# A change to a kernel

A Trainium2 kernel in raw Bass. Each change is traced through the code before it is run; then its result is given, and at the end why.

## The inputs

From the reference program:

~~~python
kernel_name = 'mk_decoder_preln_d4_seqx_r8_040d6f'
~~~

The reference program's inputs, by name, type and shape:

~~~text
x: float32 [8, 128, 128]
ctx_1024: float32 [8, 128, 128]
mask_BxS2_bf1: bool [8, 128]
L0_attn_ln_w: float32 [128]
L0_attn_ln_b: float32 [128]
L0_attn_W_in: float32 [128, 512]
L0_attn_conv_w: float32 [256, 1, 4]
L0_attn_conv_b: float32 [256]
L0_attn_W_xproj: float32 [256, 136]
L0_attn_W_dt: float32 [8, 256]
L0_attn_b_dt: float32 [256]
L0_attn_A_log: float32 [256, 64]
L0_attn_D: float32 [256]
L0_attn_W_out: float32 [256, 128]
L0_xattn_W_q: float32 [128, 128]
L0_xattn_W_kv: float32 [128, 256]
L0_xattn_W_c: float32 [128, 128]
L0_ffn_gate_weight: float32 [8, 128]
L0_ffn_w_gate: float32 [8, 64, 128]
L0_ffn_w_up: float32 [8, 64, 128]
L0_ffn_w_down: float32 [8, 128, 64]
L0_ffn_ws_gate: float32 [128, 128]
L0_ffn_ws_up: float32 [128, 128]
L0_ffn_ws_down: float32 [128, 128]
L1_attn_qkv_w: float32 [384, 128]
L1_attn_qkv_b: float32 [384]
L1_attn_proj_w: float32 [128, 128]
L1_attn_proj_b: float32 [128]
L1_attn_rel_pos_emb: float32 [255, 128]
L1_xattn_W: float32 [128, 256]
L1_xattn_b: float32 [128]
L1_ffn_Wg: float32 [128, 16]
L1_ffn_bg: float32 [16]
L1_ffn_bias: float32 [16]
L1_ffn_W1: float32 [16, 128, 256]
L1_ffn_b1: float32 [16, 256]
L1_ffn_W2: float32 [16, 256, 128]
L1_ffn_b2: float32 [16, 128]
L2_attn_wq: float32 [128, 128]
L2_attn_wk: float32 [128, 32]
L2_attn_wv: float32 [128, 32]
L2_attn_wo: float32 [128, 128]
L2_xattn_w_sim: float32 [384]
L2_xattn_b_sim: float32 [1]
L2_xattn_W_qv: float32 [512, 128]
L2_xattn_b_qv: float32 [128]
L2_ffn_ln1_w: float32 [128]
L2_ffn_ln1_b: float32 [128]
L2_ffn_ln2_w: float32 [128]
L2_ffn_ln2_b: float32 [128]
L2_ffn_Wqkv: float32 [128, 384]
L2_ffn_bqkv: float32 [384]
L2_ffn_Wo: float32 [128, 128]
L2_ffn_bo: float32 [128]
L2_ffn_gate_W: float32 [128, 8]
L2_ffn_fc1_w: float32 [8, 512, 128]
L2_ffn_fc1_b: float32 [8, 512]
L2_ffn_fc2_w: float32 [8, 128, 512]
L2_ffn_fc2_b: float32 [8, 128]
L3_attn_W_attn: float32 [128, 256]
L3_attn_b_attn: float32 [256]
L3_attn_W_k2: float32 [128, 128]
L3_attn_b_k2: float32 [128]
L3_attn_W_proj: float32 [128, 128]
L3_attn_b_proj: float32 [128]
L3_xattn_Wq: float32 [128, 128]
L3_xattn_bq: float32 [128]
L3_xattn_Wk: float32 [128, 128]
L3_xattn_bk: float32 [128]
L3_xattn_Wv: float32 [128, 128]
L3_xattn_bv: float32 [128]
L3_xattn_Wo: float32 [128, 128]
L3_xattn_bo: float32 [128]
L3_ffn_shared_up: float32 [512, 128]
L3_ffn_shared_gate: float32 [512, 128]
L3_ffn_shared_down: float32 [128, 512]
L3_ffn_routed_up: float32 [7, 512, 128]
L3_ffn_routed_gate: float32 [7, 512, 128]
L3_ffn_routed_down: float32 [7, 128, 512]
L3_ffn_router_w: float32 [7, 128]
~~~

## The kernel

This version passes the check below. Parts that the changes do not touch are left out, as marked.

~~~python
from contextlib import ExitStack
import numpy as np
import concourse.bass as bass
from concourse import mybir
F32 = mybir.dt.float32
BF16 = mybir.dt.bfloat16
U8 = mybir.dt.uint8
U32 = mybir.dt.uint32
I32 = mybir.dt.int32
ACT = mybir.ActivationFunctionType
ALU = mybir.AluOpType
AX = mybir.AxisListType
B, S, D = 8, 128, 128
T = B * S
HALF = 512
H, DH = 16, 8
HG = 4
NG = H // HG
EPS = 1e-5
NEG = -1.0e30
BIG = float(2 ** 30)
INNER, STATE, RANK, TAPS = 256, 64, 8, 4
IC = INNER // 128
FREQ = S // 2 + 1
PAIRS, QUADS = 64, 16
ROW = D + 2
BLOCKS = {"L1f": 31, "L2f": 23, "L3f": 22}
class Steps:
    def __init__(self, sem):
        self.sem, self.n, self.i, self.k = sem, 0, None, 0
    def inc(self, instruction):
        instruction.then_inc(self.sem, 1)
        if self.i is None:
            self.n += 1
            return self.n
        self.k += 1
        return self.i * self.per + (self.n + self.k)
    def done(self, engine, instruction):
        engine.wait_ge(self.sem, self.inc(instruction))
# ... lines 40 to 47 left out
        self.sem, self.n, self.base = sem, 0, 0
# ... lines 49 to 54 left out
    def __init__(self, sem, depth, spare=0):
        self.sem, self.depth, self.spare = sem, depth, spare
# ... lines 57 to 62 left out
    table, at = {}, 0
# ... lines 64 to 86 left out
ROWS = [("L1a_bv", D), ("L1a_bo", D), ("L1x_b", D), ("L1f_bg", 16), ("L1f_bias", 16), ("L2x_b", D), ("L2x_bsim", 1),
        ("L2f_bv", D), ("L2f_bo", D), ("L3a_bo", D),
        ("L3x_bq", D), ("L3x_bk", D), ("L3x_bv", D), ("L3x_bo", D)]
# ... lines 90 to 101 stand in the diff
        self.XN = sb("XN", [S, B, D])
        self.XNT = sb("XNT", [D, T])
        self.CT = sb("CT", [D, T])
# ... lines 105 to 126 stand in the diff
        self.loaded_small = sem("loaded_small")
        self.stored = sem("stored")
        self.pe_steps, self.act_steps = Steps(sem("pe_steps")), Steps(sem("act_steps"))
        self.dve_steps, self.pool_steps = Steps(sem("dve_steps")), Steps(sem("pool_steps"))
        self.stats_ready, self.rstd_ready = sem("stats_ready"), sem("rstd_ready")
        self.normed, self.turned = sem("normed"), sem("turned")
        self.kh_ready, self.scored, self.maxed = (sem(n) for n in ("kh_ready", "scored", "maxed"))
# ... lines 134 to 144 left out
        self.added = Ring(sem("added"), 8)
        self.n_expert = self.n_unit = self.n_hunit = self.n_b2 = self.n_turn = 0
        self.logits_done, self.route_exped = sem("logits_done"), sem("route_exped")
# ... lines 148 to 155 stand in the diff
        self.tallies[name].base = self.tallies[name].n
        return self.tallies[name]
    def load_table(self, act, func):
        self.act_steps.done(act, self.nc.scalar.activation(self.scratch[:], self.neghalf[:, 0:1], func))
    def w(self, name, rows=slice(0, 128)):
        for table, pack in ((MAMBA_AT, self.mamba_pack), (SMALL_AT, self.small_pack)):
            if name in table:
                at, n = table[name]
                return pack[rows, at:at + n]
        raise KeyError(name)
    def row(self, name):
        at, n = ROWS_AT[name]
        return self.row_pack[:, at:at + n]
def bcast_mid(ap, n):
    return ap.unsqueeze(1).to_broadcast([ap.shape[0], n, ap.shape[1]])
def bcast_last(ap, n):
    return ap.unsqueeze(2).to_broadcast([ap.shape[0], ap.shape[1], n])
# ... lines 173 to 175 left out
def start_stage(nc, m):
    d = m.dram
    with nc.Block() as block:
        @block.sync
# ... lines 180 to 189 stand in the diff
            nc.gpsimd.memset(m.neghalf[:], -0.5)
        @block.tensor
# ... lines 192 to 197 left out
                act.sem_inc(ring.sem, ring.start)
        @block.vector
# ... lines 200 to 209 stand in the diff
def norm_stage(nc, m, src, dst, weight=None, bias=None):
    with ExitStack() as ctx:
        norm = Norm(nc, m, ctx, src, dst, weight, bias)
        norm.emit(ctx.enter_context(nc.Block()))
class Norm:
    def __init__(self, nc, m, ctx, src, dst, weight=None, bias=None):
# ... lines 216 to 218 left out
        self.stats = ctx.enter_context(nc.sbuf_tensor(f"stats{n}", [S, B, 6], F32))
        self.mv = ctx.enter_context(nc.sbuf_tensor(f"mv{n}", [S, B, 2], F32))
        self.ve = ctx.enter_context(nc.sbuf_tensor(f"ve{n}", [S, B], F32))
        self.rstd = ctx.enter_context(nc.sbuf_tensor(f"rstd{n}", [S, B], F32))
        self.ps = ctx.enter_context(nc.psum_tensor(f"norm_ps{n}", [D, T], F32))
    def emit(self, block, complete=None):
        nc, m, n, src, dst, ps = self.nc, self.m, self.n, self.src, self.dst, self.ps
        stats, mv, ve, rstd, weight, bias = self.stats, self.mv, self.ve, self.rstd, self.weight, self.bias
        HB = B // 2
# ... lines 228 to 239 left out
        def _(dve):
            for half in range(2):
# ... lines 242 to 246 left out
                dve.wait_ge(m.dve_steps.sem, v)
                for b in batches:
                    v = m.dve_steps.inc(nc.vector.bn_aggr(mv[:, b, :], stats[:, b, :]))
                dve.wait_ge(m.dve_steps.sem, v)
# ... lines 251 to 313 left out
def attention_inputs(nc, m, parts, v_source=None, v_weight=None, v_bias=None, turn=None, fresh=False):
# ... lines 315 to 317 left out
    with ExitStack() as ctx:
# ... lines 319 to 358 left out
        def _(dve):
            if turn:
                for u, (j, half) in enumerate(units):
# ... lines 362 to 365 left out
                    nc.vector.tensor_tensor(swapped[u][:], product[1], turn[1](half), ALU.mult).then_inc(m.evac, 1)
# ... lines 367 to 393 left out
def attend(nc, m, QT, KT, O, bias, beside=None):
# ... lines 395 to 397 left out
    UNITS = B * NG
    with ExitStack() as ctx:
        sb = lambda name, shape, dt=F32: ctx.enter_context(nc.sbuf_tensor(f"{name}_a{call}", shape, dt))
# ... lines 401 to 421 left out
        def _(pe):
# ... lines 423 to 427 left out
            def score(u):
                g, b = u % NG, u // NG
                rows = slice(32 * g, 32 * g + 32)
# ... lines 431 to 434 left out
            def turn(u):
# ... lines 436 to 450 left out
            def turn_back(b):
                pe.wait_ge(m.po_copied, B0 + b + 1)
                if b >= 1:
                    pe.wait_ge(m.out_done, B0 + b)
                for g in range(NG):
                    t = nc.tensor.transpose(back[:, g, :], POs[b % 2][:, g, :], ident)
                t.then_inc(m.turned_back, 1)
# ... lines 458 to 512 left out
        def _(act):
# ... lines 514 to 521 left out
            def evacuate(b):
# ... lines 523 to 525 left out
                nc.scalar.activation(POs[b % 2][:], PO[:], ACT.Copy).then_inc(m.po_copied, 1)
# ... lines 527 to 533 left out
def out_project(nc, m, O, weight, bias_row=None, bias_times=1.0, target=None, norm=None):
    Y = m.X if target is None else target
    n = m.n_tail
    m.n_tail += 1
    with ExitStack() as ctx:
        OT = ctx.enter_context(nc.sbuf_tensor(f"OT{n}", [D, T], F32))
        ps = ctx.enter_context(nc.psum_tensor(f"tail_t{n}", [D, T], F32))
        py = ctx.enter_context(nc.psum_tensor(f"tail_y{n}", [S, B, D], F32))
# ... lines 542 to 560 left out
        def _(act):
            for half in range(2):
                act.wait_ge(m.proj, base_p + half + 1)
                nc.scalar.activation(OT[:, halves[half]], ps[:, halves[half]], ACT.Copy).then_inc(m.evac, 1)
        @block.vector
        def _(dve):
            if bias_row is not None:
                m.dve_steps.done(dve, nc.vector.scalar_tensor_tensor(
                    out=Y[:], in0=bcast_mid(bias_row, B), scalar=bias_times, in1=Y[:], op0=ALU.mult, op1=ALU.add))
        def add(dve, half):
            dve.wait_ge(m.proj, base_p + 3 + half)
            bs = slice(4 * half, 4 * half + 4)
            return m.dve_steps.sem, m.dve_steps.inc(
                nc.vector.tensor_tensor(Y[:, bs, :], Y[:, bs, :], py[:, bs, :], ALU.add))
        norm.emit(block, add)
class EarlyWork:
    def __init__(self, nc, m, ctx, ps):
        self.nc, self.m, self.ps = nc, m, ps[0:H, 0:2 * S]
        self.table = ctx.enter_context(nc.sbuf_tensor("table", [128, 2, H], F32))
        self.tableT = ctx.enter_context(nc.sbuf_tensor("tableT", [H, 2 * S], F32))
        self.mask = m.O[:].rearrange("p b d -> p (b d)")
    def emit(self, block):
# ... lines 583 to 592 stand in the diff
            sp.dma_start(m.pos_bias[:], bass.AP(tab.tensor, tab.offset, [[1, S], [2 * S, H], [1, S]])
                         ).then_inc(m.bias_loaded, 16)
            for layer in ("L1f", "L2f", "L3f"):
                slots = m.dram[f"slots_{layer}"]
# ... lines 597 to 603 stand in the diff
        def _(pe):
            pe.wait_ge(summed, 1)
            for c in range(2):
                t = nc.tensor.transpose(ps[:, c * 128:(c + 1) * 128], table[:, c, :], m.w("ident"))
            t.then_inc(turned, 1)
# ... lines 609 to 628 stand in the diff
            for out, name in ((m.causalb, "causal"), (m.strictb, "strict"), (m.flipb, "flip")):
                nc.gpsimd.tensor_copy(out[:], m.w(name))
            nc.gpsimd.tensor_scalar(m.not_earlierb[:], m.w("causal"), 0.0, -1.0, ALU.is_gt, ALU.add)
def add_products(nc, m, terms, bias_row=None):
    with ExitStack() as ctx:
        py = ctx.enter_context(nc.psum_tensor(f"sum_y{m.n_proj}", [S, B, D], F32))
# ... lines 635 to 646 left out
        def _(dve):
            if bias_row is not None:
                m.dve_steps.done(dve, nc.vector.tensor_tensor(m.X[:], m.X[:], bcast_mid(bias_row, B), ALU.add))
        def add(dve, half):
            dve.wait_ge(m.proj, base + half + 1)
            bs = slice(4 * half, 4 * half + 4)
            return m.dve_steps.sem, m.dve_steps.inc(
                nc.vector.tensor_tensor(m.X[:, bs, :], m.X[:, bs, :], py[:, bs, :], ALU.add))
        norm.emit(block, add)
def mamba_stage(nc, m):
    norm_stage(nc, m, m.X, m.XN)
# ... lines 658 to 682 stand in the diff
         c_done, c_copied, delta_done, delta_copied, low_ready, e_ready, w_ready, ln_ready, delta_ready,
         du_ready) = (m.sem(f"mamba_{n}") for n in (
# ... lines 685 to 689 left out
        W_in, W_dt = m.w("W_in"), m.w("W_dt", slice(0, RANK))
        W_x = m.w("W_xproj").rearrange("p (c n) -> p c n", c=IC)
        cols = [slice(0, HALF), slice(HALF, T)]
        HB = B // 2
# ... lines 694 to 696 left out
        def _(sp):
            for h in halves:
                sp.wait_ge(du_ready, h + 1)
                for c in range(IC):
                    rows = m.dram["du_rows"][h * HB:(h + 1) * HB, c, :, :].rearrange("b r t -> r b t")
                    sp.dma_start(rows, du[:, c, cols[h]].rearrange("r (b t) -> r b t", b=HB)).then_inc(du_stored[h], 16)
# ... lines 703 to 730 left out
        def _(act):
            nc.scalar.activation(A[:].rearrange("p c n -> p (c n)"), m.w("A_log"), ACT.Exp).then_inc(a_ready, 1)
            for h in halves:
                for c in range(IC):
                    act.wait_ge(x_done, h * IC + c + 1)
                    nc.scalar.activation(padded[c][:, h * HB:(h + 1) * HB, TAPS - 1:],
                                         Xp[c][:].rearrange("p (b s) -> p b s", b=HB), ACT.Copy).then_inc(x_copied, 1)
            for h in halves:
                for c in range(IC):
                    act.wait_ge(g_done, h * IC + c + 1)
                    nc.scalar.activation(gate[:, c, cols[h]], Gp[c][:], ACT.Silu).then_inc(g_copied, 1)
            def silu(h):
                act.wait_ge(conv_done, (h + 1) * IC)
                nc.scalar.activation(u[:, :, cols[h]], conv[:, :, cols[h]], ACT.Silu).then_inc(u_ready, 1)
            silu(0)
            for h in halves:
                act.wait_ge(dt_done, h + 1)
                nc.scalar.activation(dt_low[:, cols[h]], DTp[:], ACT.Copy).then_inc(dt_copied, 1)
# ... lines 749 to 751 left out
                nc.scalar.activation(B2[:, cols[h]], Xp[0][:], ACT.Copy).then_inc(b_copied, 1)
                act.wait_ge(c_done, h + 1)
                nc.scalar.activation(C2[:, cols[h]], Xp[1][:], ACT.Copy).then_inc(c_copied, 1)
# ... lines 755 to 758 left out
            for h in halves:
                act.wait_ge(low_ready, h + 1)
                nc.scalar.activation(e[:, :, cols[h]], low[:, :, cols[h]], ACT.Exp).then_inc(e_ready, 1)
            for h in halves:
                act.wait_ge(w_ready, h + 1)
                nc.scalar.activation(ln_w[:, :, cols[h]], w[:, :, cols[h]], ACT.Ln).then_inc(ln_ready, 1)
        @block.vector
        def _(dve):
# ... lines 767 to 805 left out
            for h in halves:
# ... lines 807 to 810 left out
                nc.vector.tensor_tensor(at(du, h), at(delta, h), at(u, h), ALU.mult).then_inc(du_ready, 1)
        @block.gpsimd
        def _(pool):
            for c in range(IC):
                nc.gpsimd.memset(padded[c][:, :, 0:TAPS - 1], 0.0).then_inc(pads_ready, 1)
# ... lines 816 to 822 left out
def mamba_output(nc, m, gate, y):
    W_out = m.w("W_out").rearrange("p (c n) -> p c n", c=IC)
    with ExitStack() as ctx:
        py = ctx.enter_context(nc.psum_tensor("mamba_y", [S, B, D], F32))
        norm = Norm(nc, m, ctx, m.X, m.XN)
        early = EarlyWork(nc, m, ctx, norm.ps)
        gated = m.sem("mamba_gated")
        block = ctx.enter_context(nc.Block())
        base = m.n_proj
        m.n_proj += 2
        @block.vector
        def _(dve):
            for half in range(2):
                at = slice(half * HALF, (half + 1) * HALF)
                for c in range(IC):
                    nc.vector.tensor_tensor(y[:, c, at], y[:, c, at], gate[:, c, at], ALU.mult).then_inc(gated, 1)
        @block.tensor
        def _(pe):
            for b in range(B):
                if b % 4 == 0:
                    pe.wait_ge(gated, 2 * (b // 4 + 1))
                for c in range(IC):
                    t = nc.tensor.matmul(py[:, b, :], y[:, c, b * S:(b + 1) * S], W_out[:, c, :], start=(c == 0),
                                         stop=(c == IC - 1))
                if b % 4 == 3:
                    t.then_inc(m.proj, 1)
        early.emit(block)
        def add(dve, half):
            dve.wait_ge(m.proj, base + half + 1)
            bs = slice(4 * half, 4 * half + 4)
# ... lines 853 to 873 stand in the diff
            m.sem(f"scan_{n}") for n in ("multiplied", "decayed", "fed", "scanned", "c_placed", "summed",
                                         "sum_copied", "sum_turned", "y_copied", "zeroed"))
        place = lambda k: (k // (2 * PER), k // PER % 2, k % PER // 4, k % 4)
        block = ctx.enter_context(nc.Block())
        @block.sync
        def _(sp):
            rows = m.dram["du_rows"]
            for k in range(TILES):
                b, c, side, q = place(k)
                if k % (TILES // 2) == 0:
                    sp.wait_ge(du_stored[k // (TILES // 2)], 16 * IC)
                if k >= R:
                    sp.wait_ge(scanned, k - R + 1)
                first = ((b * IC + c) * 128 + 64 * side + 8 * q) * S
                for j in range(2):
# ... lines 889 to 896 stand in the diff
                b = place(k)[0]
                pool.wait_ge(spread_loaded[k % R], 32 * (k // R + 1))
                x = ring[k % R].rearrange("p s i t -> p (s i) t")
                nc.gpsimd.tensor_tensor(x, x, bcast_mid(B2[:, b * S:(b + 1) * S], PER), ALU.mult).then_inc(fed, 1)
        @block.tensor
        def _(pe):
            def multiply(k):
                b, c, side, q = place(k)
                if k >= DEEP:
                    pe.wait_ge(scanned, k - DEEP + 1)
                else:
                    pe.wait_ge(zeroed, DEEP)
                for i in range(4):
                    for s in range(2):
                        g = 2 * side + s
                        strip = slice(32 * g, 32 * g + 32)
                        t = nc.tensor.matmul(
                            decay[k % DEEP][:, s, i, 1:S],
# ... lines 915 to 961 stand in the diff
                    window = bass.AP(first.tensor, first.offset, [first.ap[0], [16 * 32, 8], [34, 16]])
# ... lines 963 to 1001 stand in the diff
class Route:
    def __init__(self, nc, m, ctx, E, weight, kind, comb, rows=(), onehot=None, ps=None):
        self.nc, self.m, self.E, self.weight, self.kind, self.comb, self.rows = nc, m, E, weight, kind, comb, rows
# ... lines 1005 to 1008 left out
        sb = lambda name, shape, dt=F32: ctx.enter_context(nc.sbuf_tensor(f"{name}_r{n}", shape, dt))
# ... lines 1010 to 1012 left out
        self.ps = ps if ps is not None else ctx.enter_context(nc.psum_tensor(f"logits{n}", [S, B, EP], F32))
    def emit(self, block):
# ... lines 1015 to 1084 left out
        def _(act):
# ... lines 1086 to 1088 left out
            elif kind == "softmax_all":
                act.wait_ge(m.dve_steps.sem, v["shifted"])
                t = nc.scalar.activation(val[:, :, 0:E], val[:, :, 0:E], ACT.Exp)
            else:
                act.wait_ge(m.dve_steps.sem, v["second"])
                t = nc.scalar.activation(tmp[:], tmp[:], ACT.Exp)
            t.then_inc(m.route_exped, 1)
def sparse_stage(nc, m, layer, routed, FC, kind, func, weights, source, rows=(), b2=None, gated=False, last=False,
                 residual=None, affine=None):
    E, EP = routed, 16 if routed > 8 else 8
# ... lines 1099 to 1112 left out
    with ExitStack() as ctx:
        sb = lambda name, shape, dt=F32: ctx.enter_context(nc.sbuf_tensor(f"{name}_s{call}", shape, dt))
        bank = lambda name: ctx.enter_context(nc.psum_tensor(f"{name}_s{call}", [128, HALF], F32))
        sem = lambda name: m.tally(name)
        onehot = sb("onehot", [S, EP, 16], BF16)
        seen, place, count = sb("seen", [S, N]), sb("place", [S, EP, 16]), sb("count", [S, EP, 16])
        blocks, ends, first = sb("blocks", [S, EP]), sb("ends", [S, EP]), sb("first", [S, EP])
        slot, slot_i = sb("slot", [S, 16]), sb("slot_i", [S, 16], I32)
        past, expert, expert_i = sb("past", [1, NB, EP]), sb("expert", [1, NB]), sb("expert_i", [1, NB], I32)
        dead = [m.mamba_pack[:, 128:], m.small_pack[:, SMALL_AT["L0x_q"][0]:SMALL_AT[f"{layer}_router"][0]]]
        W = [space[:, i * WIDTH:(i + 1) * WIDTH] for space in dead for i in range(space.shape[1] // WIDTH)]
        W += [sb(f"W{i}", [128, WIDTH])[:] for i in range(2)]
        DEEP = len(W)
# ... lines 1126 to 1131 left out
        Y = [bank(f"Y{i}") for i in range(2)]
# ... lines 1133 to 1138 left out
        else:
            comb, part, combT = sb("comb", [S, B, EP]), sb("part", [S, B, EP]), sb("combT", [EP, T])
# ... lines 1141 to 1149 left out
        w_loaded = [sem(f"w_loaded{i}_") for i in range(DEEP)]
# ... lines 1151 to 1169 left out
        def _(sp):
            def fetch(j):
                e = sp.value_load(expert_i[0:1, j:j + 1], min_val=0, max_val=E - 1)
                if j >= DEEP:
                    sp.wait_ge(downed.sem, downed.at(j - DEEP + 1))
                sp.dma_start(W[j % DEEP], weights[bass.ds(e, 1)].squeeze(0)).then_inc(w_loaded[j % DEEP].sem, w_loaded[j % DEEP].by(16))
            if gated:
                sp.dma_start(shared[:], weights[E]).then_inc(shared_loaded.sem, shared_loaded.by(16))
            sp.wait_ge(listed.sem, listed.at(1))
            for j in range(min(DEEP, NB)):
                fetch(j)
            sp.wait_ge(scattered.sem, scattered.at(16 * 16))
            for q, js in enumerate(GROUPS):
                rows = slots[js[0] * 128:(js[-1] + 1) * 128, :].rearrange("(j p) d -> p j d", p=128)
                sp.dma_start(xs[:, js[0]:js[-1] + 1, :], rows).then_inc(slots_loaded[q].sem, slots_loaded[q].by(16))
            for j in range(DEEP, NB):
                fetch(j)
            sp.wait_ge(returned.sem, returned.at(16 * NB))
            for half in range(2):
                for k in range(2):
                    rows = m.dram["results"][k * T + half * HALF:k * T + (half + 1) * HALF, :]
                    sp.dma_start(back[:, k, halves[half], :], rows.rearrange("(b t) d -> t b d", t=S)
                                 ).then_inc(brought[half].sem, brought[half].by(16))
            if last:
                for half in range(2):
                    sp.wait_ge(combined.sem, combined.at(half + 1))
                    sp.dma_start(m.dram["out"][:, halves[half], :], m.X[:, halves[half], :]).then_inc(m.stored, 16)
# ... lines 1197 to 1216 left out
        def _(pe):
            def turn(q):
# ... lines 1219 to 1225 left out
            def up(j):
                u = BESIDE + j
                pe.wait_ge(w_loaded[j % DEEP].sem, w_loaded[j % DEEP].at(16 * (j // DEEP + 1)))
# ... lines 1229 to 1308 left out
        def _(act):
            for k in range(2):
                nc.scalar.activation(rows_out[:, k, :, 0:D], source[:], ACT.Copy).then_inc(copied_out.sem, copied_out.by(1))
# ... lines 1312 to 1332 left out
        def _(dve):
# ... lines 1334 to 1352 left out
            nc.vector.tensor_copy(slot_i[:], slot[:]).then_inc(placed.sem, placed.by(1))
# ... lines 1354 to 1357 left out
            def gate(u, out):
# ... lines 1359 to 1386 left out
            else:
# ... lines 1388 to 1391 left out
                nc.vector.tensor_tensor(comb[:], comb[:], part[:], ALU.add).then_inc(comb_ready.sem, comb_ready.by(1))
# ... lines 1393 to 1421 left out
def ffn0_stage(nc, m):
# ... lines 1423 to 1426 left out
    with ExitStack() as ctx:
        sb = lambda name, shape, dt=F32: ctx.enter_context(nc.sbuf_tensor(f"{name}_f0", shape, dt))
# ... lines 1429 to 1431 left out
        at = lambda c: slice(c * 128, (c + 1) * 128)
        hid_ready, spread_done, spread_used = (m.sem(n) for n in ("f0_hidden", "f0_spread", "f0_spread_used"))
        with ExitStack() as inner:
# ... lines 1435 to 1446 left out
            def _(pe):
                for u, (c, half) in enumerate(units):
# ... lines 1449 to 1453 left out
                    if u == 5:
                        pe.wait_ge(m.dve_steps.sem, route.comb_value)
# ... lines 1456 to 1467 left out
            def _(act):
                for u, (c, half) in enumerate(units):
                    act.wait_ge(m.proj, base_p + u + 1)
                    nc.scalar.activation(hid[:, c, cols(half)], G[u % 2][:], ACT.Silu)
                    nc.scalar.activation(up[:, c, cols(half)], U[u % 2][:], ACT.Copy).then_inc(m.evac, 1)
# ... lines 1473 to 1493 left out
def cross_attention0(nc, m):
    m.V = m.sb("V", [S, B, H, 32])
    m.pos_parts = [m.sb(f"pos_part{k}", [S, H, S], BF16) for k in range(3)]
    with ExitStack() as ctx:
        sb = lambda name, shape, dt=F32: ctx.enter_context(nc.sbuf_tensor(f"{name}_x0", shape, dt))
# ... lines 1499 to 1505 left out
        def split_bias(pool, k):
# ... lines 1507 to 1510 left out
            elif k < 4:
                part = m.pos_parts[k - 1]
# ... lines 1513 to 1520 left out
        sb = lambda name, shape, dt=F32: ctx.enter_context(nc.sbuf_tensor(f"{name}_a1", shape, dt))
# ... lines 1522 to 1531 left out
def ffn1_stage(nc, m):
    sparse_stage(nc, m, "L1f", 16, 2, "softmax_two", ACT.Relu, m.dram["L1f_w"], m.XN,
                 rows=(m.row("L1f_bg"), m.row("L1f_bias")), b2=m.w("L1f_b2", slice(0, 16)))
def attention2(nc, m):
    with ExitStack() as ctx:
        sb = lambda name, shape, dt=F32: ctx.enter_context(nc.sbuf_tensor(f"{name}_a2", shape, dt))
        QT, KT = sb("QT", [D, T]), sb("KT", [D, T])
        attention_inputs(nc, m, [(QT, m.XNT, m.w("L2a_q"), m.w("L2a_qs")), (KT, m.XNT, m.w("L2a_k"), m.w("L2a_ks"))],
                         m.XNT, m.w("L2a_v"),
                         turn=[lambda half, t=t: bcast_mid(m.w(t), B // 2) for t in ("rope2c", "rope2s")])
        attend(nc, m, QT, KT, m.O, bias=m.causal)
    out_project(nc, m, m.O, m.w("L2a_o"))
def bidirectional2(nc, m):
    with ExitStack() as outer:
        sb = lambda name, shape, dt=F32: outer.enter_context(nc.sbuf_tensor(f"{name}_x2", shape, dt))
# ... lines 1547 to 1553 left out
        with ExitStack() as ctx:
            sim = ctx.enter_context(nc.psum_tensor("sim", [S, B, S], F32))
            small = ctx.enter_context(nc.psum_tensor("small_x2", [S, 256], F32))
# ... lines 1557 to 1560 left out
            with nc.Block() as block:
# ... lines 1562 to 1582 left out
                def _(pe):
# ... lines 1584 to 1592 left out
                    nc.tensor.transpose(small[0:B, 128:256], best[:], m.w("ident")).then_inc(m.proj, 2)
# ... lines 1594 to 1599 left out
        with ExitStack() as ctx:
            pt = ctx.enter_context(nc.psum_tensor("pt_x2", [S, T], F32))
            hat = ctx.enter_context(nc.psum_tensor("hat", [D, T], F32))
            small = ctx.enter_context(nc.psum_tensor("small2", [S, 256], F32))
# ... lines 1604 to 1606 left out
            with nc.Block() as block:
                @block.tensor
                def _(pe):
                    nc.tensor.transpose(small[:, 0:B], batt[:], m.w("ident", slice(0, B))[:, 0:B]).then_inc(m.proj, 1)
# ... lines 1611 to 1627 left out
                def _(act):
                    act.wait_ge(m.proj, base_p + 1)
                    nc.scalar.activation(battT[:], small[:, 0:B], ACT.Copy).then_inc(m.evac, 1)
                    for half in range(2):
                        act.wait_ge(m.proj, base_p + 2 + half)
                        nc.scalar.activation(PTs[:, halves[half]], pt[:, halves[half]], ACT.Copy).then_inc(m.evac, 1)
                    for half in range(2):
                        act.wait_ge(m.proj, base_p + 5 + half)
                        nc.scalar.activation(F2[:, halves[half]], hat[:, halves[half]], ACT.Copy).then_inc(m.evac, 1)
# ... lines 1637 to 1652 left out
        sb = lambda name, shape, dt=F32: ctx.enter_context(nc.sbuf_tensor(f"{name}_b2", shape, dt))
# ... lines 1654 to 1663 left out
        sb = lambda name, shape, dt=F32: ctx.enter_context(nc.sbuf_tensor(f"{name}_a3", shape, dt))
# ... lines 1665 to 1697 left out
        sb = lambda name, shape, dt=F32: outer.enter_context(nc.sbuf_tensor(f"{name}_x3", shape, dt))
# ... lines 1699 to 1764 left out
def autocorrelation_inputs(nc, m, transforms):
    with ExitStack() as ctx:
# ... lines 1767 to 1807 left out
        def _(act):
            for u, (k, w, x, half) in enumerate(units):
                act.wait_ge(m.proj, base_p + u + 1)
                nc.scalar.activation(transforms[k][:, cols(half)], pt[u % 4][:], ACT.Copy).then_inc(m.evac, 1)
# ... lines 1812 to 1833 left out
def pack(table, total, arrays, rows=128):
    out = np.zeros((rows, total), np.float32)
    for name, (at, n) in table.items():
# ... lines 1837 to 1846 left out
    row, at = 32 * g + 8 * q + 4 * j + r, 64 * j + 32 * (g // 2) + 8 * q + 4 * (g % 2) + r
# ... lines 1848 to 1935 left out
def big_arrays(i):
# ... lines 1937 to 1939 left out
    rel = np.zeros((2 * S, D), np.float32)
# ... lines 1941 to 1949 left out
    gate, up, down = (np.concatenate([i[f"L3_ffn_routed_{n}"], i[f"L3_ffn_shared_{n}"][None]]).transpose(0, 2, 1)
# ... lines 1951 to 1955 left out
def kernel(**inputs):
# ... lines 1957 to 1970 left out
    dram = {name: nc.dram_tensor(name, list(v.shape), mybir.dt.from_np(v.dtype), kind="ExternalInput").ap()
            for name, v in arrays.items()}
    dram["rel_table"] = nc.dram_tensor("rel_table", [H, 2 * S], F32, kind="Internal").ap()
    dram["du_rows"] = nc.dram_tensor("du_rows", [B, IC, 128, S], F32, kind="Internal").ap()
    for layer, blocks in BLOCKS.items():
        dram[f"slots_{layer}"] = nc.dram_tensor(f"slots_{layer}", [blocks * 128, ROW], F32, kind="Internal").ap()
    dram["results"] = nc.dram_tensor("results", [2 * T + max(BLOCKS.values()) * 128, D], F32, kind="Internal").ap()
    dram["out"] = nc.dram_tensor("out", [S, B, D], F32, kind="ExternalOutput").ap()
# ... lines 1979 to 1981 left out
~~~

## The check

Each version is built for the chip and then run in the instruction-level simulator with its race detector on. The run must end, and the outputs must be finite and agree with the reference within bounds. A version can fail by a data race, a semaphore race, a deadlock, NaN or inf, wrong values, a read of memory that it has not written, or a refusal by the build. The simulator fills memory that was never written with NaN and refuses most reads of bytes that still belong to an earlier tile.

## Change 1, to the kernel above

~~~diff
--- before.py
+++ after.py
@@ -90,12 +90,16 @@
 MAMBA_AT, MAMBA_N = layout(MAMBA)
 SMALL_AT, SMALL_N = layout(SMALL)
 ROWS_AT, ROWS_N = layout(ROWS)
+AREA = 8 * B * S
+SMALL_SPACE = -(-max(SMALL_N, AREA) // 8) * 8
 class Model:
     def __init__(self, nc, ctx, dram):
         self.nc, self.dram = nc, dram
         self.n_norm = self.n_attn = self.n_tail = self.n_moe = self.n_route = 0
         def sb(name, shape, dt=F32):
             return ctx.enter_context(nc.sbuf_tensor(name, shape, dt))
+        def sb_above(name, shape, dt=F32):
+            return ctx.enter_context(nc.sbuf_tensor(name, shape, dt, side="right"))
         def sem(name):
             return ctx.enter_context(nc.semaphore(name))
         self.X = sb("X", [S, B, D])
@@ -105,22 +109,15 @@
         self.CTOK = sb("CTOK", [S, B, D])
         self.O = sb("O", [S, B, D])
         self.mamba_pack = sb("mamba_pack", [128, MAMBA_N])
-        self.small_pack = sb("small_pack", [128, SMALL_N])
-        self.row_pack = sb("row_pack", [128, ROWS_N])
         self.neghalf, self.scratch = sb("neghalf", [S, B]), sb("scratch", [S, 1])
         self.identb = sb("identb", [128, 128], BF16)
-        self.causalb, self.strictb = sb("causalb", [S, S], BF16), sb("strictb", [S, S], BF16)
-        self.flipb = sb("flipb", [S, S], BF16)
         self.causal = lambda g, b: [(self.identb[:], bcast_mid(self.causalb[:], HG))]
         self.strict = lambda g, b: [(self.identb[:], bcast_mid(self.strictb[:], HG))]
         self.onesb, self.not_earlierb = sb("onesb", [S, S], BF16), sb("not_earlierb", [S, S], BF16)
-        self.run_on = sb("run_on", [128, 17 * 16])
         self.slots_set = sem("slots_set")
-        self.rel = sb("rel", [128, 2, D])
         self.pos_bias = sb("pos_bias", [S, H, S])
         self.mask8 = sb("mask8", [128, T], U8)
         self.masked_cos, self.masked_sin = sb("masked_cos", [D, B, S]), sb("masked_sin", [D, B, S])
-        self.q_mask, self.k_mask = sb("q_mask", [128, T], BF16), sb("k_mask", [128, T], BF16)
         self.bias_loaded = sem("bias_loaded")
         self.ctx_mean = sb("ctx_mean", [D, B])
         self.loaded_x, self.loaded_mamba, self.loaded_rest = sem("loaded_x"), sem("loaded_mamba"), sem("loaded_rest")
@@ -148,8 +145,17 @@
         self.comb_turned, self.comb_copied, self.b2_done = sem("comb_turned"), sem("comb_copied"), sem("b2_done")
         self.rings = {"tensor": [self.up_done, self.y_done], "vector": [self.h_done, self.added],
                       "scalar": [self.act_done]}
-        self.sb, self.sem = sb, sem
+        self.sb, self.sb_above, self.sem = sb, sb_above, sem
+        self.small_pack = None
         self.tallies = {}
+    def allocate_above(self):
+        sb = self.sb_above
+        self.small_pack = sb("small_pack", [128, SMALL_SPACE])
+        self.row_pack, self.rel = sb("row_pack", [128, ROWS_N]), sb("rel", [128, 2, D])
+        self.q_mask, self.k_mask = sb("q_mask", [128, T], BF16), sb("k_mask", [128, T], BF16)
+        self.causalb, self.strictb = sb("causalb", [S, S], BF16), sb("strictb", [S, S], BF16)
+        self.flipb = sb("flipb", [S, S], BF16)
+        self.run_on = sb("run_on", [128, 17 * 16])
     def tally(self, name):
         if name not in self.tallies:
             self.tallies[name] = Tally(self.sem(f"moe_{name}"))
@@ -180,10 +186,6 @@
         def _(sp):
             sp.dma_start(m.X[:], d["x"]).then_inc(m.loaded_x, 16)
             sp.dma_start(m.mamba_pack[:], d["mamba"]).then_inc(m.loaded_mamba, 16)
-            sp.dma_start(m.row_pack[:], d["rows"].to_broadcast([128, ROWS_N])).then_inc(m.loaded_rest, 16)
-            sp.dma_start(m.CT[:], d["ctx_feat"]).then_inc(m.loaded_rest, 16)
-            sp.dma_start(m.CTOK[:], d["ctx_tok"]).then_inc(m.loaded_rest, 16)
-            sp.dma_start(m.rel[:], d["rel_pos"]).then_inc(m.loaded_rest, 16)
             sp.dma_start(m.mask8[:], d["mask"].to_broadcast([128, T])).then_inc(m.loaded_rest, 16)
         @block.gpsimd
         def _(pool):
@@ -200,10 +202,6 @@
         def _(dve):
             for ring in m.rings["vector"]:
                 dve.sem_inc(ring.sem, ring.start)
-            m.dve_steps.inc(nc.vector.memset(m.q_mask[:], 0.0))
-            m.dve_steps.done(dve, nc.vector.memset(m.k_mask[:], 0.0))
-            nc.vector.memset(m.q_mask[32:33, :], 1.0)
-            nc.vector.memset(m.k_mask[32:33, :], BIG)
             dve.wait_ge(m.loaded_x, 16)
             dve.wait_ge(m.loaded_mamba, 16)
             nc.vector.tensor_copy(m.identb[:], m.w("ident"))
@@ -583,10 +581,13 @@
         nc, m, table, tableT, mask, ps = self.nc, self.m, self.table, self.tableT, self.mask, self.ps
         summed, turned, copied, stored = (m.sem(n) for n in ("table_summed", "table_turned", "table_copied",
                                                              "table_stored"))
-        widened = m.sem("mask_widened")
+        widened, masks_set = m.sem("mask_widened"), m.sem("masks_set")
         tab = m.dram["rel_table"]
         @block.sync
         def _(sp):
+            sp.wait_ge(m.loaded_rest, 16)
+            sp.dma_start(m.rel[:], m.dram["rel_pos"]).then_inc(m.loaded_rest, 16)
+            sp.dma_start(m.row_pack[:], m.dram["rows"].to_broadcast([128, ROWS_N])).then_inc(m.loaded_rest, 16)
             sp.wait_ge(copied, 1)
             sp.dma_start(tab, tableT[:]).then_inc(stored, 16)
             sp.wait_ge(stored, 16)
@@ -597,7 +598,7 @@
                 sp.dma_start(slots, m.dram["slots"][0:slots.shape[0], :]).then_inc(m.slots_set, 16)
         @block.vector
         def _(dve):
-            dve.wait_ge(m.loaded_rest, 80)
+            dve.wait_ge(m.loaded_rest, 48)
             nc.vector.tensor_reduce(table[:], m.rel[:].rearrange("p c (h d) -> p c h d", h=H), AX.X,
                                     ALU.add).then_inc(summed, 1)
         @block.tensor
@@ -609,20 +610,27 @@
             pe.wait_ge(copied, 1)
         @block.scalar
         def _(act):
-            act.wait_ge(m.loaded_rest, 80)
+            act.wait_ge(m.loaded_rest, 16)
             nc.scalar.activation(mask, m.mask8[:], ACT.Copy).then_inc(widened, 1)
             act.wait_ge(widened, 1)
+            act.wait_ge(masks_set, 2)
             nc.scalar.activation(m.q_mask[0:1, :], mask[0:1, :], ACT.Copy)
             nc.scalar.activation(m.k_mask[0:1, :], mask[0:1, :], ACT.Copy, scale=-BIG)
             act.wait_ge(turned, 1)
             nc.scalar.activation(tableT[:], ps, ACT.Copy).then_inc(copied, 1)
         @block.gpsimd
         def _(pool):
+            for at in (m.q_mask, m.k_mask):
+                m.pool_steps.inc(nc.gpsimd.memset(at[:], 0.0))
             nc.gpsimd.memset(m.onesb[:], 1.0)
             m.pool_steps.done(pool, nc.gpsimd.memset(m.run_on[:], 1.0))
-            nc.gpsimd.memset(m.run_on[:, 0:16 * 16].rearrange("p (e g) -> p e g", g=16)[:, :, 0], 0.0)
+            m.pool_steps.done(pool, nc.gpsimd.memset(m.run_on[:, 0:16 * 16].rearrange("p (e g) -> p e g", g=16)[:, :, 0], 0.0))
+            nc.gpsimd.memset(m.q_mask[32:33, :], 1.0).then_inc(masks_set, 1)
+            pool.wait_ge(masks_set, 1)
+            nc.gpsimd.memset(m.k_mask[32:33, :], BIG).then_inc(masks_set, 1)
+            pool.wait_ge(masks_set, 2)
             pool.wait_ge(widened, 1)
-            pool.wait_ge(m.loaded_small, 16)
+            pool.wait_ge(m.loaded_small, 48)
             view = mask.rearrange("p (b s) -> p b s", b=B)
             for out, name in ((m.masked_cos, "rope0c"), (m.masked_sin, "rope0s")):
                 nc.gpsimd.tensor_tensor(out[:], view, bcast_mid(m.w(name), B), ALU.mult)
@@ -658,25 +666,29 @@
     norm_stage(nc, m, m.XN, m.O, m.w("ln_w"), m.w("ln_b"))
     with ExitStack() as outer:
         sb = lambda name, shape, dt=F32: outer.enter_context(nc.sbuf_tensor(name, shape, dt))
-        u, gate, delta, du = (sb(name, [128, IC, T]) for name in ("u", "gate", "delta", "du"))
-        A = sb("A", [128, IC, STATE])
+        u, gate, delta = (sb(name, [128, IC, T]) for name in ("u", "gate", "delta"))
         A_pairs = sb("A_pairs", [128, IC, QUADS, 2, STATE])
         D_order = sb("D_order", [128, IC, 128])
-        B2, C2 = sb("B2", [128, T]), sb("C2", [128, T])
+        B2, C2 = m.CT, m.CTOK[:].rearrange("p b d -> p (b d)")
         Cz = sb("Cz", [128, S, 32])
         du_stored = [m.sem(f"du_stored{h}") for h in range(2)]
-        mamba_inputs(nc, m, u, gate, delta, du, A, A_pairs, D_order, B2, C2, Cz, du_stored)
-        scan_block(nc, m, u, delta, du, A_pairs, D_order, B2, C2, Cz, du_stored)
-        mamba_output(nc, m, gate, du)
-def mamba_inputs(nc, m, u, gate, delta, du, A, A_pairs, D_order, B2, C2, Cz, du_stored):
+        with ExitStack() as scan:
+            space = scan.enter_context(nc.sbuf_tensor("states", [128, 2 * AREA + SMALL_SPACE], F32, side="right"))
+            du = space[:, 2 * AREA + SMALL_SPACE - IC * T:].rearrange("p (c t) -> p c t", c=IC)
+            mamba_inputs(nc, m, u, gate, delta, du, space, A_pairs, D_order, B2, C2, Cz, du_stored)
+            scan_block(nc, m, u, delta, space, A_pairs, D_order, B2, C2, Cz, du_stored)
+        m.allocate_above()
+        mamba_output(nc, m, gate, u)
+def mamba_inputs(nc, m, u, gate, delta, du, space, A_pairs, D_order, B2, C2, Cz, du_stored):
     with ExitStack() as ctx:
         sb = lambda name, shape, dt=F32: ctx.enter_context(nc.sbuf_tensor(name, shape, dt))
         ps = lambda name, rows=128: ctx.enter_context(nc.psum_tensor(name, [rows, HALF], F32))
-        padded = [sb(f"padded{c}", [128, B, S + TAPS - 1]) for c in range(IC)]
-        conv = sb("conv", [128, IC, T])
-        dt_low = sb("dt_low", [RANK, T])
-        low, e, w, ln_w = (m.small_pack[:, k * IC * T:(k + 1) * IC * T].rearrange("p (c t) -> p c t", c=IC)
-                           for k in range(4))
+        A = space[:, 6 * IC * T:6 * IC * T + IC * STATE].rearrange("p (c n) -> p c n", c=IC)
+        padded = [space[:, 2 * AREA + c * B * (S + TAPS - 1):2 * AREA + (c + 1) * B * (S + TAPS - 1)].rearrange(
+            "p (b s) -> p b s", b=B) for c in range(IC)]
+        low, e, w, ln_w, conv = (space[:, k * IC * T:(k + 1) * IC * T].rearrange("p (c t) -> p c t", c=IC)
+                                 for k in range(5))
+        dt_low = space[0:RANK, 5 * IC * T:5 * IC * T + T]
         Xp, Gp, Dp = ([ps(f"{name}{c}") for c in range(IC)] for name in ("Xp", "Gp", "Dp"))
         DTp = ps("DTp", RANK)
         (pads_ready, x_done, x_copied, g_done, g_copied, conv_done, u_ready, dt_done, dt_copied, b_done, b_copied,
@@ -853,21 +865,26 @@
             return m.dve_steps.sem, m.dve_steps.inc(
                 nc.vector.tensor_tensor(m.X[:, bs, :], m.X[:, bs, :], py[:, bs, :], ALU.add))
         norm.emit(block, add)
-def scan_block(nc, m, u, delta, du, A_pairs, D_order, B2, C2, Cz, du_stored):
-    UNITS, PER, DEEP = B * IC, 8, 3
+def scan_block(nc, m, u, delta, space, A_pairs, D_order, B2, C2, Cz, du_stored):
+    UNITS, PER, DEEP, PARTS = B * IC, 8, 3, 7
+    BOTH = IC * PER
     TILES = UNITS * PER
     with ExitStack() as ctx:
         sb = lambda name, shape, dt=F32: ctx.enter_context(nc.sbuf_tensor(name, shape, dt))
-        h = [m.small_pack[:, 0:S * PAIRS], sb("h1", [128, S * PAIRS])[:]]
-        at_token = [a.rearrange("p (x t) -> p x t", t=S) for a in h]
+        starts = [0, AREA, AREA + SMALL_SPACE]
+        area = lambda n: starts[(n + 1) % 3]
+        def at_token(b, token):
+            first = space[:, area(IC * b) + token:area(IC * b) + token + 1]
+            return bass.AP(first.tensor, first.offset,
+                           [first.ap[0], [area(IC * b + 1) - area(IC * b), IC], [S, PAIRS]])
         flat = lambda a: a.rearrange("p b d -> p (b d)")
         ring = [flat(m.XN[:]), m.XNT[:], flat(m.O[:]), flat(m.masked_cos[:]), flat(m.masked_sin[:]),
                 flat(m.pos_bias[:, 0:H // 2, :]), flat(m.pos_bias[:, H // 2:, :])]
         R = len(ring)
         ring = [a.rearrange("p (s i t) -> p s i t", s=2, i=4) for a in ring]
-        Ys = [sb(f"Ys{k}", [128, 2, PAIRS]) for k in range(2)]
+        Ys = sb("Ys", [128, 2, IC, PAIRS])
         decay = [ctx.enter_context(nc.psum_tensor(f"decay{k}", [128, 2, 4, S], F32)) for k in range(DEEP)]
-        Y = ctx.enter_context(nc.psum_tensor("Y", [128, 4, 2, PAIRS], F32))
+        Y = ctx.enter_context(nc.psum_tensor("Y", [128, 2, 2, IC, PAIRS], F32))
         YT = ctx.enter_context(nc.psum_tensor("YT", [128, 4, S], F32))
         spread_loaded = [m.sem(f"spread_loaded{k}") for k in range(R)]
         multiplied, decayed, fed, scanned, c_placed, summed, sum_copied, sum_turned, y_copied, zeroed = (
@@ -889,8 +906,12 @@
                     sp.dma_start(ring[k % R][64 * j:64 * j + 64],
                                  bass.AP(rows.tensor, rows.offset + first + 4 * j * S,
                                          [[0, 64], [32 * S, 2], [S, 4], [1, S]])).then_inc(spread_loaded[k % R], 16)
-            sp.wait_ge(summed, UNITS - 1)
-            sp.dma_start(m.small_pack[:], m.dram["small"]).then_inc(m.loaded_small, 16)
+            sp.wait_ge(summed, B - 1)
+            sp.dma_start(space[:, 2 * AREA:2 * AREA + SMALL_N], m.dram["small"]).then_inc(m.loaded_small, 16)
+            sp.wait_ge(fed, TILES)
+            sp.dma_start(m.CT[:], m.dram["ctx_feat"]).then_inc(m.loaded_small, 16)
+            sp.wait_ge(c_placed, B)
+            sp.dma_start(m.CTOK[:], m.dram["ctx_tok"]).then_inc(m.loaded_small, 16)
         @block.gpsimd
         def _(pool):
             for k in range(TILES):
@@ -915,47 +936,47 @@
                             A_pairs[strip, c, 4 * q + i, :, :].rearrange("p j n -> p (j n)"),
                             delta[strip, c, b * S + 1:(b + 1) * S], start=True, stop=True)
                 t.then_inc(multiplied, 1)
-            def gather(n, part):
-                b = n // IC
+            def gather(b, part):
                 if part == 0:
-                    pe.wait_ge(scanned, (n + 1) * PER)
+                    pe.wait_ge(scanned, (b + 1) * BOTH)
                     pe.wait_ge(c_placed, b + 1)
-                    if n >= 2:
-                        pe.wait_ge(sum_copied, n - 1)
-                half = part // 2
-                for turn in range(8 * (part % 2), 8 * (part % 2) + 8):
+                    if b >= 2:
+                        pe.wait_ge(sum_copied, b - 1)
+                for turn in range(32 * part // PARTS, 32 * (part + 1) // PARTS):
+                    half = turn // 16
                     for i in range(4):
-                        token = 64 * half + 16 * i + turn
-                        t = nc.tensor.matmul(Y[32 * i:32 * i + 32, n % 2, half, :], Cz[:, token, :],
-                                             at_token[n % 2][:, :, token], start=(turn == 0), stop=(turn == 15))
-                if part == 3:
+                        token = 64 * half + 16 * i + turn % 16
+                        t = nc.tensor.matmul(Y[32 * i:32 * i + 32, b % 2, half, :, :], Cz[:, token, :],
+                                             at_token(b, token), start=(turn % 16 == 0), stop=(turn % 16 == 15))
+                if part == PARTS - 1:
                     t.then_inc(summed, 1)
-            def turn_back(n):
-                b, c = n // IC, n % IC
-                pe.wait_ge(sum_copied, n + 1)
-                if n >= 2:
-                    pe.wait_ge(y_copied, n - 1)
-                for j in range(2):
-                    rows = slice(64 * j, 64 * j + 64)
-                    for half in range(2):
-                        at = slice(64 * half, 64 * half + 64)
-                        nc.tensor.matmul(YT[rows, n % 2, at], D_order[:, c, rows],
-                                         u[:, c, b * S + 64 * half:b * S + 64 * half + 64], start=True, stop=False)
-                        t = nc.tensor.matmul(YT[rows, n % 2, at], Ys[n % 2][:, half, :],
-                                             m.w("alternate")[:, rows], start=False, stop=True)
+            def turn_back(b):
+                pe.wait_ge(sum_copied, b + 1)
+                if b >= 1:
+                    pe.wait_ge(y_copied, b)
+                for c in range(IC):
+                    for j in range(2):
+                        rows = slice(64 * j, 64 * j + 64)
+                        for half in range(2):
+                            at = slice(64 * half, 64 * half + 64)
+                            nc.tensor.matmul(YT[rows, c, at], D_order[:, c, rows],
+                                             u[:, c, b * S + 64 * half:b * S + 64 * half + 64], start=True, stop=False)
+                            t = nc.tensor.matmul(YT[rows, c, at], Ys[:, half, c, :], m.w("alternate")[:, rows],
+                                                 start=False, stop=True)
                 t.then_inc(sum_turned, 1)
-            for k in range(TILES + 18):
+            for k in range(TILES + 12):
                 if k < TILES:
                     multiply(k)
-                if k >= 11 and (k - 11) % 8 < 4 and (k - 11) // 8 < UNITS:
-                    gather((k - 11) // 8, (k - 11) % 8)
-                if k >= 17 and (k - 17) % 8 == 0 and (k - 17) // 8 < UNITS:
-                    turn_back((k - 17) // 8)
+                b, slot = (k - BOTH - 2) // BOTH, (k - BOTH - 2) % BOTH
+                if 0 <= b and slot < PARTS:
+                    gather(b, slot)
+                if 0 <= b and slot == PARTS + 2:
+                    turn_back(b)
         @block.scalar
         def _(act):
             def place_c(b):
                 if b:
-                    act.wait_ge(summed, IC * b)
+                    act.wait_ge(summed, b)
                 for j in range(2):
                     rows = slice(64 * j, 64 * j + 64)
                     first = Cz[rows, 0, j:j + 1]
@@ -963,39 +984,42 @@
                     t = nc.scalar.activation(window, C2[rows, b * S:(b + 1) * S].rearrange("p (i m) -> p i m", i=8),
                                              ACT.Copy)
                 t.then_inc(c_placed, 1)
-            def copy_sum(n):
-                act.wait_ge(summed, n + 1)
-                nc.scalar.activation(Ys[n % 2][:], Y[:, n % 2, :, :], ACT.Copy).then_inc(sum_copied, 1)
-            def copy_y(n):
-                b, c = n // IC, n % IC
-                if n == 0:
-                    for stored in du_stored:
-                        act.wait_ge(stored, 16 * IC)
-                act.wait_ge(sum_turned, n + 1)
-                nc.scalar.activation(du[:, c, b * S:(b + 1) * S], YT[:, n % 2, :], ACT.Copy).then_inc(y_copied, 1)
+            def copy_sum(b):
+                act.wait_ge(summed, b + 1)
+                if b:
+                    act.wait_ge(sum_turned, b)
+                nc.scalar.activation(Ys[:], Y[:, b % 2, :, :, :], ACT.Copy).then_inc(sum_copied, 1)
+            def copy_y(b):
+                act.wait_ge(sum_turned, b + 1)
+                nc.scalar.activation(u[:, :, b * S:(b + 1) * S], YT[:, 0:IC, :], ACT.Copy).then_inc(y_copied, 1)
             place_c(0)
-            for k in range(TILES + 19):
+            for k in range(TILES + 13):
                 if k < TILES:
                     act.wait_ge(multiplied, k + 1)
                     x = decay[k % DEEP][:, :, :, 1:S].rearrange("p s i t -> p (s i) t")
                     nc.scalar.activation(x, x, ACT.Exp).then_inc(decayed, 1)
-                if k % 16 == 8 and 0 < k // 16 < B:
-                    place_c(k // 16)
-                if k >= 15 and (k - 15) % 8 == 0 and (k - 15) // 8 < UNITS:
-                    copy_sum((k - 15) // 8)
-                if k >= 18 and (k - 18) % 8 == 0 and (k - 18) // 8 < UNITS:
-                    copy_y((k - 18) // 8)
+                b, slot = (k - BOTH - 2) // BOTH, (k - BOTH - 2) % BOTH
+                if b >= 0:
+                    if slot == PARTS:
+                        copy_sum(b)
+                    if slot == PARTS + 1 and b + 1 < B:
+                        place_c(b + 1)
+                    if slot == PARTS + 3:
+                        copy_y(b)
         @block.vector
         def _(dve):
             for k in range(DEEP):
                 nc.vector.memset(decay[k][:, :, :, 0:1], 0.0).then_inc(zeroed, 1)
             for k in range(TILES):
                 n = k // PER
-                out = h[n % 2][:, k % PER * T:(k % PER + 1) * T]
+                out = space[:, area(n) + k % PER * T:area(n) + (k % PER + 1) * T]
                 dve.wait_ge(decayed, k + 1)
                 dve.wait_ge(fed, k + 1)
-                if n >= 2 and k % PER == 0:
-                    dve.wait_ge(summed, n - 1)
+                if n == 1 and k % PER == 0:
+                    for stored in du_stored:
+                        dve.wait_ge(stored, 16 * IC)
+                if n >= 3 and k % PER == 0:
+                    dve.wait_ge(summed, (n - 3) // IC + 1)
                 nc.vector.tensor_tensor_scan(out, decay[k % DEEP][:].rearrange("p s i t -> p (s i t)"),
                                              ring[k % R].rearrange("p s i t -> p (s i t)"), 0.0, ALU.mult,
                                              ALU.add).then_inc(scanned, 1)
~~~

### Trace

1. Hunks in order.
   - Constants: AREA = 8192 floats (32 KiB per partition), SMALL_SPACE = max(SMALL_N, 8192) rounded up to 8. `sb_above` is new.
   - Model: small_pack, row_pack, rel, q_mask, k_mask, causalb, strictb, flipb and run_on move into `allocate_above`.
   - start_stage: the rows, CT, CTOK and rel loads and the mask memsets go.
   - EarlyWork: rel and rows are loaded here, the mask memsets move to Pool, `masks_set` is new, and the counts become 16/48/48.
   - mamba_stage: `states` is new, B2/C2 are views of CT/CTOK, and y becomes u. mamba_inputs: its scratch becomes slices of `space`.
   - scan_block: three areas, a gather per b, Y and Ys reshaped, new slots, and the small/CT/CTOK loads.

2. Layout of `space` in mamba_inputs. low, e, w, ln_w and conv fill 0..10239; dt_low 10240..11263; A 12288..12415; padded 16384..18479 (2*8*131 = 2096). du takes the last 2048 floats, starting at 14336+SMALL_SPACE, so at least 22528. Nothing overlaps.

3. Areas. `starts[(n + 1) % 3]` gives area(0)=8192, area(1)=8192+SS, area(2)=0. Can a scan overwrite du before its store? Only area(1) covers du, and its first writer is n=1, which waits `dve.wait_ge(stored, 16 * IC)` for both halves. Unit 0 ends at 16383, below du. Closed.

4. Reuse. The wait is `summed >= (n - 3) // IC + 1`. n=3 reuses unit 0 (b=0): needs 1. n=4 reuses unit 1: 1. n=5 reuses unit 2 (b=1): 2. n=15 reuses unit 12 (b=6): 7. Each names the owning b.

5. Can this deadlock? n=3 starts at tile 24. `summed` reaches 1 on PE at k=24 (slot 6), behind multiply(24), which needs scanned 22, and gather part 0 at k=18, which needs scanned 16. DVE supplies 24 first. n=5 starts at tile 40; gather(1) runs k=34..40, needing scanned 32, c_placed 2 and multiply(40)'s scanned 38. place_c(1) is on ACT at k=26 and needs summed 1. n=7 starts at 56, where gather(2) ends. The pattern repeats every 16 tiles.

6. Last trips. gather(7) runs k=130..136; it waits scanned 128 and c_placed 8, and place_c(7) is at k=122. copy_sum(7) is at k=137, turn_back(7) at k=139, the last of range(140), and copy_y(7) at k=140, the last of range(141). turn_back(b) waits y_copied b, set by copy_y(b-1) at 16b+12, before 16b+27. copy_sum(b) waits sum_turned b, set at PE k=16b+11. No cycle.

7. PSUM. decay takes 6 banks; Y is 2*2*2*64 = 512 floats, one bank; YT one. Total 8. Does gather(b+1) write Y's bank while ACT reads it? copy_sum(b) precedes place_c(b+1) on ACT, and gather(b+1) waits `c_placed, b + 2`. The Trainium skill states ScalarE's queue is strict FIFO, so the copy is before that increment. YT: turn_back(b+1) waits y_copied b+1. Closed.

8. Accumulation flags. Seven parts cut 32 turns at 0,4,9,13,18,22,27,32. start is at turns 0 and 16, stop at 15 and 31; half 1 opens after half 0 closes. The Trainium skill's PSUM page says a first matmul clears bits over bank × quadrants, not data, so finished halves survive. The four i's use separate quadrants. In YT every start matmul is followed by its own accumulating partner before the next start.

9. Moving operand of gather: [128], [difference, 2], [128, 64], 128 columns, matching the output [32, 2, 64]. For b=2 the step is -(8192+SS). Is it encodable? The old views `small_pack[:, 0:S * PAIRS]` need SMALL_N >= 8192, and SBUF capacity keeps SS near 11000 or less, so the magnitude is below 32768. Both ends lie inside `space`.

10. Cz and Ys are single buffers. place_c(b+1) waits summed b+1, and copy_sum(b) waits sum_turned b. copy_y writes u columns of b after turn_back(b) read them; later turns read other columns. multiply reads delta, not u. Closed.

11. Final loads. Small goes to 16384.. after summed >= 7. Who still uses area(1)? Its last unit is 13 (b=6), already gathered; units 14 and 15 use 0..16383. CT is loaded after `fed, TILES`, when Pool has finished B2; CTOK after c_placed 8, when C2 is finished. Pool later waits 48 = 3 × 16, the full sum.

12. Does small_pack name the bytes loaded? `states` is right-aligned with 2*AREA+SS floats and is released before `m.allocate_above()`. The first allocation there is SMALL_SPACE, so if the right side grows down from the top it starts at float 2*AREA of `states`, the DMA's start. The multiple of 8 floats keeps 32-byte padding from shifting it. The write is under `states` and the read under `small_pack`; by address they are the same bytes, written. A check of ownership by name would refuse this, and that stays the main risk.

13. Early loads. `loaded_rest` reaches 16 from mask8 alone; rel and rows are issued after SP waits 16, so ACT's 16 has one meaning. DVE waits 48. Their buffers lie where areas were, a block earlier. Any other wait on `loaded_rest` is not printed.

14. Masks. Pool zeroes both, then `done` on run_on waits on a count that includes both memsets. Row 32 of each follows, chained by masks_set. ACT waits masks_set 2 before row 0. q_mask and k_mask are SBUF, legal for Pool. The moved names first appear after allocate_above; `w` before it resolves names in MAMBA_AT, "alternate" having had to live there already, since small was loaded after the scan.

15. Space in scan. Removed bytes: du 8192, A 512, B2/C2 8192, h1 32768, rows 5764, rel 1024, masks 4096, three bf16 tiles 768, run_on 1088: 62404. Added 65536 plus rounding, so about +3.1 KiB. Known left tiles near 102 KB plus 65.5 KB leave about 45 KB of the 208 KiB for mamba_pack and small. SMALL_N and MAMBA_N are not printed, so the total cannot be formed.

16. Weighing. No certain fault appears: areas, ring waits, banks and counts all close. The riskiest new access is small_pack read through bytes written as `states`, closed by `space[:, 2 * AREA:2 * AREA + SMALL_N]` matching the first right-side allocation. Behind it come the unseen space total and unseen waits. The forecast is that the version passes.

Verdict before the run: it passes the check (chance of passing: 71 in 100).

### Result

The version read memory that it had not written, or went out of bounds.

~~~text
RuntimeError: Attempt to read data for sbuf tensor small_pack (id: 39) accessed memory that's potentially conflicting with
  - states (line 676, 
~~~

## Trying a fix

Step 12 found this fault: the message's `small_pack` reads the bytes that `space[:, 2 * AREA:2 * AREA + SMALL_N]` loaded under `states`, allocated at line 676; the message is cut after that number. The load must write `m.small_pack` itself, after `m.allocate_above()`.

~~~diff
--- before.py
+++ after.py
@@ -589,4 +589,5 @@
             sp.dma_start(m.rel[:], m.dram["rel_pos"]).then_inc(m.loaded_rest, 16)
             sp.dma_start(m.row_pack[:], m.dram["rows"].to_broadcast([128, ROWS_N])).then_inc(m.loaded_rest, 16)
+            sp.dma_start(m.small_pack[:, 0:SMALL_N], m.dram["small"]).then_inc(m.loaded_small, 16)
             sp.wait_ge(copied, 1)
             sp.dma_start(tab, tableT[:]).then_inc(stored, 16)
@@ -907,6 +908,4 @@
                                  bass.AP(rows.tensor, rows.offset + first + 4 * j * S,
                                          [[0, 64], [32 * S, 2], [S, 4], [1, S]])).then_inc(spread_loaded[k % R], 16)
-            sp.wait_ge(summed, B - 1)
-            sp.dma_start(space[:, 2 * AREA:2 * AREA + SMALL_N], m.dram["small"]).then_inc(m.loaded_small, 16)
             sp.wait_ge(fed, TILES)
             sp.dma_start(m.CT[:], m.dram["ctx_feat"]).then_inc(m.loaded_small, 16)
~~~

The pack is now written under the name that reads it, in the block after the scan, where `rel` and `row_pack` are loaded the same way. CT, CTOK and small still add up to the 48 that Pool awaits before its first small weight. No space is added. The risks are a left-out early reader or waiter of `loaded_small`, and a later fault that this error hid. Both look smaller than the chance of a clean run. Chance of passing: 80 in 100.

The patched version passed the check.

The pass confirms that the refused read is gone once the pack is written as `m.small_pack` after its allocation, and that no left-out reader was early in this run; the version was not run on a chip. The patch is a cure, and Pool's 48 keeps its three loads. It gives up the overlap of this load with the scan; CT and CTOK keep theirs. The printed code shows no other load of this kind.

## Why change 1 failed

The deciding rule is in the check's text, "refuses most reads of bytes that still belong to an earlier tile". Data that arrives through one tensor does not pass to a tensor allocated later over the same bytes. Before the change, the load wrote `m.small_pack[:]`, the tensor that was later read, and this protected the lines.

On a chip the full count of 48 means that the data has landed, as the Trainium skill's DMA page states. If the pack starts at float 2 * AREA of the old space, as the sizes intend, its values would be right and only the checker objects. The printed code does not show that placement.

The trace in hindsight. Step 12 reached the exact place but left as a risk what the check refuses. It argued "by address they are the same bytes, written", then added that "A check of ownership by name would refuse this". The stated refusal made this a rule and not an open risk. The printed order had no write to `m.small_pack` between `m.allocate_above()` and Pool's `m.w(name)`.

Step 16 repeated the error by calling the read "closed by" the matching slice, and its "No certain fault appears" does not hold. Step 13 dealt with neighbouring tensors: `rel` and `row_pack` are written under their own names after the allocation, and that contrast pointed at `small_pack`. The patched version loads the pack beside them.

The recounted numbers stand: areas, ring waits, slots up to k=140, eight banks, and 65536 - 62404 = 3132 bytes.

To carry over. When a change prefetches data into a buffer that is released and reallocated under another name before use, find a write through the new tensor before its first read; equal addresses do not satisfy this checker.
